# A change to a kernel

A Trainium2 kernel in raw Bass. Each change is traced through the code before it is run; then its result is given, and at the end why.

## The inputs

From the reference program:

~~~python
kernel_name = 'mk_seq_preln_d1_jaxref_r2_5c68e9'
_drawn_inputs = setup_inputs
def setup_inputs(seed: int=0):
    np.random.seed(seed)
    _w = jnp.asarray
    def _L0_attn_setup():
        import jax, jax.numpy as jnp
        import numpy as np
        import math
        B, N, E, D = (4, 4096, 512, 64)
        key = jax.random.key(seed)
        kx, kq, kk, kv, ko = jax.random.split(key, 5)
        x = jax.random.normal(kx, (B, N, E), dtype=jnp.float32)
        wq = jnp.sign(jax.random.normal(kq, (D, E), dtype=jnp.float32)) / math.sqrt(E)
        wk = jnp.sign(jax.random.normal(kk, (D, E), dtype=jnp.float32)) / math.sqrt(E)
        wv = jnp.sign(jax.random.normal(kv, (D, E), dtype=jnp.float32)) / math.sqrt(E)
        wo = jnp.sign(jax.random.normal(ko, (E, D), dtype=jnp.float32)) / math.sqrt(D)
        return {'x': x, 'wq': wq, 'wk': wk, 'wv': wv, 'wo': wo}
    _L0_attn_in = _L0_attn_setup()
    def _L0_ffn_setup():
        import jax, jax.numpy as jnp
        import numpy as np
        EPS = 1e-06
        SINKHORN_ITERS = 8
        def _sinkhorn(logits, num_iters=SINKHORN_ITERS, eps=EPS):
            t = jnp.log(jnp.clip(logits, eps, None))
            for _ in range(num_iters):
                t = t - jax.nn.logsumexp(t, axis=-2, keepdims=True)
                t = t - jax.nn.logsumexp(t, axis=-1, keepdims=True)
            return jnp.exp(t)
        key = jax.random.key(seed)
        k1, k2, k3 = jax.random.split(key, 3)
        b, n, d, e, h = (4, 2048, 512, 8, 1)
        x = jax.random.normal(k1, (b, n, d), dtype=jnp.float32)
        gate_w = jax.random.normal(k2, (h, d, e), dtype=jnp.float32) * d ** (-0.5)
        experts = jax.random.normal(k3, (e, d, d), dtype=jnp.float32) * d ** (-0.5)
        return {'x': x, 'gate_w': gate_w, 'experts': experts}
    _L0_ffn_in = _L0_ffn_setup()
    _d = {'L0_attn_x': _L0_attn_in['x'], 'L0_attn_wq': _L0_attn_in['wq'], 'L0_attn_wk': _L0_attn_in['wk'], 'L0_attn_wv': _L0_attn_in['wv'], 'L0_attn_wo': _L0_attn_in['wo'], 'L0_ffn_gate_w': _L0_ffn_in['gate_w'], 'L0_ffn_experts': _L0_ffn_in['experts']}
    _x0 = _d['L0_attn_x']
    _d['L0_attn_x'] = jax.random.normal(jax.random.fold_in(jax.random.key(seed), 1), (8, 4096, 512), dtype=_x0.dtype)
    del _x0
    return _d
def setup_inputs(seed=0):
    import zlib
    import numpy as np
    out = dict(_drawn_inputs(seed))
    spreads = {}
    factors = {'L0_ffn_gate_w': 32.529, 'L0_ffn_experts': 31.91}
    for name, (base, spread) in spreads.items():
        noise = np.random.default_rng([zlib.crc32(name.encode()), seed]).standard_normal(out[name].shape)
        drawn = base * np.exp(spread * noise) if base else spread * noise
        out[name] = jnp.asarray(drawn.astype(out[name].dtype))
    for name, factor in factors.items():
        out[name] = (out[name] * factor).astype(out[name].dtype)
    return out
~~~

## The kernel

This version passes the check below. Parts that the changes do not touch are left out, as marked.

~~~python
from contextlib import ExitStack
def linear_attention_moe_kernel(nc, x, wq, wk, wv, wo, gate_w, experts, out):
    import concourse.bass as bass
    from concourse import mybir
    F32, F16, I32 = mybir.dt.float32, mybir.dt.float16, mybir.dt.int32
    ALU, ACT, AX = mybir.AluOpType, mybir.ActivationFunctionType, mybir.AxisListType
    P = 128
    B, N, E = x.shape
    D = wq.shape[0]
    X = experts.shape[0]
    CH = E // P
    TB = N // P
    K = B * TB
    GT = 4
    GB = TB // GT
    NG = B * GB
    RING = GB + 4
    CAP = N // X
    LN_EPS, CLIP_EPS, ITERS = 1e-5, 1e-6, 8
    OUT_SCALE = (3.0 / D) ** 0.5
    SY, SW, SQ, SGATE, SLOG, SX = 64.0, 256.0, 64.0, 16.0, 1.0 / 16, 16.0
# ... lines 22 to 28 stand in the diff
        def sb(name, shape, dt):
            return ctx.enter_context(nc.sbuf_tensor(name, shape, dt))
        def pb(name, shape, dt):
# ... lines 32 to 37 stand in the diff
        e_hi = big[:, 0:HE].bitcast(F16).rearrange("p (x c n) -> p x c n", x=X, c=CH)
        e_lo = big[:, HE:2 * HE].bitcast(F16).rearrange("p (x c n) -> p x c n", x=X, c=CH)
# ... lines 40 to 43 left out
        qT_w = sb("qT", [P, max(2 * K * X, RING * GT * P // 2)], F32)
        qT = qT_w[:, 0:RING * GT * P // 2].bitcast(F16).rearrange("p (l t n) -> p l t n", l=RING, t=GT)
        y0 = sb("y0", [P, GT, E], F32)
        y_w = sb("y_pair", [P, GT * E], F32)
# ... lines 48 to 56 left out
        ident = sb("ident", [P, P], F32)
        ident16 = sb("ident16", [P, P], F16)
        zero16 = sb("zero16", [P, P], F16)
# ... lines 60 to 65 left out
        squares = sb("squares", [P, GT, E], F16)
        vpe = sb("vpe", [P, GT], F32)
        rstd = sb("rstd", [P, GT], F32)
        rs = sb("rs", [P, 2, GT], F32)
# ... lines 70 to 76 stand in the diff
        wall = big[0:D, 0:3 * E].rearrange("p (m e) -> p m e", m=3)
        wod = big[:, 3 * E:4 * E].rearrange("p (c r d) -> p c r d", c=CH, r=2)
        gw = big[:, 4 * E:4 * E + CH * X].rearrange("p (c j) -> p c j", c=CH)
        gwc = big[:, 5 * E:5 * E + CH * X].rearrange("p (c j) -> p c j", c=CH)
        inv_e = sb("inv_e", [P, P], F32)
        BX, KX = B * X, K * X
# ... lines 83 to 110 stand in the diff
        tot = sb("tot", [P, X], F32)
        nt_f = sb("nt_f", [P, X], F32)
        nt_i = sb("nt_i", [P, X], I32)
        cum = sb("cum", [P, X], F32)
        start = sb("start", [P, X], F32)
# ... lines 116 to 132 stand in the diff
        o_v = out.rearrange("b (p g t) e -> b g p t e", p=P, t=GT)
        s_w = sem("weights_loaded")
# ... lines 135 to 167 left out
        s_dve = sem("vector_chain")
        s_const2 = sem("constants2_made")
# ... lines 170 to 177 stand in the diff
        s_sc = [sem(f"scattered{i}") for i in range(4)]
        s_fbn = sem("row_stats_done")
# ... lines 180 to 189 left out
        class Chain:
            def __init__(self, eng, sem):
                self.eng, self.sem, self.n = eng, sem, 0
            def __call__(self, ins, rounds=0):
                self.n += 1
                ins.then_inc(self.sem, 1)
                self.eng.wait_ge(self.sem, rounds + self.n)
                self.eng.nop(nofuse=True)
        def by_tile(a):
# ... lines 199 to 205 stand in the diff
                body(g, True, False)
            with eng.Fori(1, B) as step:
                if start:
                    start(step)
                with eng.Fori(0, GB) as g:
# ... lines 211 to 263 left out
        def _(pool):
# ... lines 265 to 274 left out
            for m in (ident, ident16):
                pool.affine_select(out=m[:, :], in_=m[:, :], compare_op=ALU.not_equal, fill=1.0, base=0,
                                   pattern=[[-1, P]], channel_multiplier=1).then_inc(s_const, 1)
            def rstd_of_group(L, h, first=False):
# ... lines 279 to 294 left out
                nc.gpsimd.tensor_tensor(nmr[:, h], nm[:, :], rs[:, h], ALU.mult).then_inc(s_rs, 1)
                nc.gpsimd.tensor_tensor(sd0[:, bass.ts(L, GT)], vpe[:, :], rstd[:, :], ALU.mult).then_inc(s_sd, 1)
            def rstd1_of_group(M):
                pool.wait_ge(s_sq, (M + 2) * GT)
                pool.wait_ge(s_r1, M + 1)
                pool.nop(nofuse=True)
                nc.gpsimd.tensor_scalar(vpe1[:, :], ssq1[:, :], 1.0 / E, LN_EPS, ALU.mult, ALU.add).then_inc(s_pool1, 1)
                pool.wait_ge(s_pool1, M + 1)
                pool.nop(nofuse=True)
# ... lines 304 to 321 stand in the diff
            rstd_of_group(1, 1, True)
            with pool.Fori(1, GB // 2 + 1) as j:
                for h in range(2):
                    rstd_of_group(j * 2 + h, h)
            with pool.Fori(GB // 2 + 1, NG // 2 + 1) as j:
                for h in range(2):
                    rstd_of_group(j * 2 + h, h)
# ... lines 329 to 334 stand in the diff
                nc.gpsimd.tensor_scalar(f, f, SX, None, ALU.mult).then_inc(s_el, 1)
                pool.wait_ge(s_el, 2 * j + 1)
                nc.gpsimd.tensor_tensor(e_lo[:, j], f, e_hi[:, j], ALU.subtract).then_inc(s_el, 1)
            pool.wait_ge(s_el, 2 * X)
            nc.gpsimd.memset(big[:, half:half + 8 * E], 0.0).then_inc(s_zero, 1)
            nc.gpsimd.memset(idx_s[:, :], int(EMPTY)).then_inc(s_zero, 1)
# ... lines 341 to 344 left out
            pool.wait_ge(s_table, 3)
            nq = pool.value_load(nq_i[0:1, 0:1], min_val=1, max_val=TILES // 4)
            def gather(i, n):
                nc.gpsimd.tensor_copy(idx_g[:, i:i + 1], table[:, bass.ts(n, 1)]).then_inc(s_idx, 1)
            def gather_rows(i):
                pool.indirect_dma_start(xg[:, i], None, rows,
                                        bass.IndirectOffsetOnAxis(ap=idx_g[:, i:i + 1], axis=0),
                                        bounds_check=B * N - 1, oob_is_err=False).then_inc(s_ga[i], 16)
            def row_rstd(i, n):
# ... lines 354 to 365 left out
                nc.gpsimd.tensor_tensor(nmr[:, 0, i:i + 1], nm[:, i:i + 1], rs[:, 0, i:i + 1], ALU.mult).then_inc(s_frs, 1)
# ... lines 367 to 402 left out
        def _(act):
# ... lines 404 to 432 left out
            def body(L, h, a1, a2):
                k = L * GT
                M = L - GB
                m = M * GT
                def square(i):
                    if a2:
# ... lines 439 to 442 left out
                        nc.scalar.activation(squares[:, i], xr[:, M % RING, i], ACT.Square, bias=nmean1[:, i:i + 1],
                                             accum_out=ssq1[:, i:i + 1]).then_inc(s_sq, 1)
                def qkv_high(i):
                    act.wait_ge(s_qkv, k + i + 1)
                    nc.scalar.activation(qkv[:, i, :, 0, :], p_qkv[i % 2][:, 0:3 * D].rearrange("p (m d) -> p m d", m=3),
                                         ACT.Copy, scale=SQ / (SY * SW)).then_inc(s_qh, 1)
                def copy_qT(i):
                    act.wait_ge(s_qt, k + i + 1)
                    act.nop(nofuse=True)
                    nc.scalar.activation(qT[:, L % RING, i], p_qT16, ACT.Copy).then_inc(s_qc, 1)
# ... lines 453 to 462 left out
            act.sem_inc(s_sq, GT)
# ... lines 464 to 470 left out
            with act.Fori(1, B) as step:
                energy(step)
                with act.Fori(0, GB // 2) as g:
                    for h in range(2):
                        body(step * GB + g * 2 + h, h, True, True)
            energy(B)
            with act.Fori(0, GB) as g:
                body(g + B * GB, 0, False, True)
# ... lines 479 to 484 stand in the diff
                act.wait_ge(s_frs, n + 1)
                nc.scalar.activation(y0[:, i], xg[:, i], ACT.Identity, bias=nmr[:, 0, i:i + 1],
                                     scale=rs[:, 0, i:i + 1]).then_inc(s_fy, 1)
            def row_high(i, n):
                act.wait_ge(s_fT, n + 1)
                nc.scalar.activation(y_hi[:, i], p_xT[i % 2][:, :], ACT.Copy).then_inc(s_fhi, 1)
# ... lines 491 to 501 left out
        def _(dve):
            for h in range(2):
                dve.wait_ge(s_setup_a, h + 1)
                for c in range(2):
                    ins = nc.vector.scalar_tensor_tensor(
                        w_lo[:, 2 * h + c, 0:3 * D], bank[h][:, c * 3 * D:(c + 1) * 3 * D], SW,
                        w_hi[:, 2 * h + c, 0:3 * D], ALU.mult, ALU.subtract)
                ins.then_inc(s_setup_v, 1)
# ... lines 510 to 513 left out
            nc.vector.tensor_tensor(gwc, gw, bank[3][:, 0:X].unsqueeze(1).to_broadcast([P, CH, X]),
                                    ALU.subtract).then_inc(s_setup_v, 1)
# ... lines 516 to 531 left out
            def body(L, h, a1, a2):
                k = L * GT
                M = L - GB
# ... lines 535 to 547 left out
                def add(i):
                    if a2:
# ... lines 550 to 552 left out
                        nc.vector.scalar_tensor_tensor(xr[:, M % RING, i], p_out[i % 2][:, :], 1.0 / SQ,
                                                       xr[:, M % RING, i], ALU.mult, ALU.add,
                                                       accum_out=sum1[:, i:i + 1]).then_inc(s_x1, 1)
# ... lines 556 to 586 left out
            with dve.Fori(1, B) as step:
                energy(step)
                with dve.Fori(0, GB // 2) as g:
                    for h in range(2):
                        body(step * GB + g * 2 + h, h, True, True)
            energy(B)
            with dve.Fori(0, GB) as g:
# ... lines 594 to 600 stand in the diff
            def rows_(a):
                return a.unsqueeze(2).to_broadcast([P, K, X])
            def sums(a):
                return V.tensor_reduce(part[:, :].rearrange("p (b j) -> p b j", b=B),
                                       a.rearrange("p (b t j) -> p b j t", b=B, j=X), AX.X, ALU.add)
# ... lines 606 to 612 stand in the diff
            chain(V.tensor_tensor(tiles(A), tiles(A), rows_(r1[:, :]), ALU.mult))
            chain(V.tensor_scalar(G, A, 1.0 / (SY * SGATE), CLIP_EPS, ALU.mult, ALU.max))
            with dve.Fori(0, ROUNDS) as r:
                n0 = chain.n
                sums(G).then_inc(s_part, 1)
                dve.wait_ge(s_sum, r + 1)
                chain(V.reciprocal(inv[:, :], total), r * 5)
                chain(V.tensor_tensor(by_tile(G), by_tile(G), to_tiles(inv[:, :]), ALU.mult), r * 5)
                chain(V.tensor_reduce(row[:, :], tiles(G), AX.X, ALU.add), r * 5)
                chain(V.reciprocal(row_r[:, :], row[:, :]), r * 5)
# ... lines 623 to 719 stand in the diff
                dve.wait_ge(s_ga[i], q * 16 + 16)
                dve.nop(nofuse=True)
                V.bn_stats(stats[:, 0, i], xg[:, i]).then_inc(s_fbn, 1)
                dve.wait_ge(s_fbn, n + 1)
                dve.nop(nofuse=True)
                V.bn_aggr(mv[:, 0, i], stats[:, 0, i]).then_inc(s_fmv, 1)
            def row_rest(i, n):
                dve.wait_ge(s_fhi, n + 1)
                V.tensor_tensor(y_lo[:, i], p_xT[i % 2][:, :], y_hi[:, i], ALU.subtract).then_inc(s_flo, 1)
# ... lines 729 to 731 left out
            with dve.Fori(0, TILES // 4) as q:
                with dve.If(q < nq):
                    for i in range(4):
# ... lines 735 to 739 left out
                        V.scalar_tensor_tensor(yo[:, i], p_out[i % 2][:, :], 1.0 / (SY * SX), xg[:, i],
                                               ALU.mult, ALU.add).then_inc(s_fin, 1)
# ... lines 742 to 745 left out
        def _(pe):
            pe.sem_inc(s_lo, 2)
            pe.sem_inc(s_ql, 2)
            pe.sem_inc(s_qc, 1)
            pe.sem_inc(s_x1, 2)
            pe.sem_inc(s_fin, 2)
            pe.wait_ge(s_const, 2)
            pe.wait_ge(s_w, 16 * 6)
            for h in range(2):
                for c in range(2):
                    for m in range(3):
                        ins = nc.tensor.transpose(bank[h][:, c * 3 * D + m * D:c * 3 * D + (m + 1) * D],
# ... lines 758 to 785 left out
            def transpose(n, i):
                pe.wait_ge(s_y, n + 1)
                for c in range(CH):
                    ins = nc.tensor.transpose(p_xT[i % 2][:, c * P:(c + 1) * P], y0[:, i, c * P:(c + 1) * P],
                                              ident[:, :])
                ins.then_inc(s_T, 1)
            def body(L, a1, a2):
                k = L * GT
                M = L - GB
# ... lines 795 to 803 left out
                def project(i):
                    pe.wait_ge(s_ql, k + i + 1)
                    pe.nop(nofuse=True)
                    if a1:
                        pe.wait_ge(s_lo, k + i + 3)
                        for c in range(CH):
# ... lines 810 to 812 left out
                            ins = nc.tensor.matmul(p_qkv[i % 2][:, 0:NC], y_lo[:, i, f], w_hi[:, c], start=False,
                                                   stop=c == CH - 1)
                    if a2:
                        for g, first in ((g_hi, True), (g_lo, False)):
                            ins = nc.tensor.matmul(p_qkv[i % 2][:, NC:NC + X], qT[:, M % RING, i], g[:, E:E + X],
                                                   start=first, stop=not first)
                    ins.then_inc(s_qkv, 1)
# ... lines 820 to 841 left out
            with pe.Fori(1, B) as step:
                energy(step)
                zero_energy(True)
                with pe.Fori(0, GB) as g:
                    body(step * GB + g, True, True)
                zero_energy(False).then_inc(s_en, 1)
# ... lines 848 to 877 stand in the diff
            def row_transpose(i, n):
                pe.wait_ge(s_fy, n + 1)
                for c in range(CH):
                    ins = nc.tensor.transpose(p_xT[i % 2][:, c * P:(c + 1) * P], y0[:, i, c * P:(c + 1) * P], ident[:, :])
                ins.then_inc(s_fT, 1)
            row_transpose(0, 0)
            with pe.Fori(0, TILES // 4) as q:
                with pe.If(q < nq):
                    for i in range(4):
# ... lines 887 to 891 left out
                        for c in range(CH):
# ... lines 893 to 895 left out
                            ins = nc.tensor.matmul(p_out[i % 2][:, :], y_lo[:, i, f], e_hi[:, j, c], start=False,
                                                   stop=c == CH - 1)
                        ins.then_inc(s_fmm, 1)
# ... lines 899 to 918 left out
~~~

## The check

Each version is built for the chip and then run in the instruction-level simulator with its race detector on. The run must end, and the outputs must be finite and agree with the reference within bounds. A version can fail by a data race, a semaphore race, a deadlock, NaN or inf, wrong values, a read of memory that it has not written, or a refusal by the build. The simulator fills memory that was never written with NaN and refuses most reads of bytes that still belong to an earlier tile.

## Change 1, to the kernel above

~~~diff
--- before.py
+++ after.py
@@ -22,7 +22,9 @@
     NC = 3 * D + X
     TILES = -(-(K + X) // 4) * 4
     TABLE = TILES + 4
-    HALF = TABLE
+    WIN = CAP // P + 1
+    WX = WIN * X
+    HT = TB // 2
     EMPTY = float(1 << 20)
     ctx = ExitStack()
     with ctx:
@@ -32,6 +34,7 @@
             return ctx.enter_context(nc.psum_tensor(name, shape, dt))
         def sem(name):
             return ctx.enter_context(nc.semaphore(name))
+        ROUNDS, BITS, BB = ITERS, 30, 5
         big = sb("big", [P, RING * GT * E], F32)
         xr = big[:, :].rearrange("p (l t e) -> p l t e", l=RING, t=GT)
         HE = X * CH * E // 2
@@ -70,7 +73,8 @@
         nm = sb("nm", [P, GT], F32)
         nmr = sb("nmr", [P, 2, GT], F32)
         mhalf = sb("mhalf", [P, GT], F32)
-        lg = sb("lg", [P, K + TB, 2 * X], F32)
+        LG = max(K + TB, (2 * P + 6 * WX) * HT // (4 * X) + 1)
+        lg = sb("lg", [P, LG, 2 * X], F32)
         bank = [pb(f"bank{i}", [P, 512], F32) for i in range(8)]
         p_xT, p_qkv, p_out, p_en, p_qT = bank[0:2], bank[2:4], bank[4:6], bank[6], bank[7]
         p_qT16 = p_qT[:, 0:P // 2].bitcast(F16)
@@ -83,28 +87,44 @@
         gates = sb("gates", [P, KX], F32)
         work_a = sb("work_a", [P, KX], F32)
         work_b, work_c = qT_w[:, 0:KX], qT_w[:, KX:2 * KX]
-        work_d, work_e = y0[:, :, :].rearrange("p i e -> p (i e)")[:, 0:KX], y_w[:, 0:KX]
+        work_d = y0[:, :, :].rearrange("p i e -> p (i e)")[:, 0:KX]
+        g_halves = gates[:, :].rearrange("p (b h t j) -> p h t b j", b=B, h=2, t=HT)
+        g_order = work_a[:, :].rearrange("p (t h b j) -> p t h b j", t=HT, h=2, b=B)
+        gT = y_w[0:2 * BX, 0:HT * P]
         sd0 = sb("sd0", [P, K + 2 * GT], F32)
         r1 = sb("r1", [P, K], F32)
         row = sb("row", [P, K], F32)
         row_r = sb("row_r", [P, K], F32)
+        m_max = sb("m_max", [P, K], F16)
         pos_i = sb("pos_i", [P, K], I32)
         lo_i = sb("lo_i", [P, K], I32)
         hi_i = sb("hi_i", [P, K], I32)
-        lo_f = sb("lo_f", [P, K], F32)
-        hi_f = sb("hi_f", [P, K], F32)
-        tok_a = sb("tok_a", [P, K], F32)
-        tok_b = sb("tok_b", [P, K], F32)
+        lo16 = sb("lo16", [P, K], F16)
+        hi16 = sb("hi16", [P, K], F16)
+        tok_a = sb("tok_a", [P, B], F32)
+        tok_b = sb("tok_b", [P, TB], F16)
         part = sb("part", [P, BX], F32)
         inv = sb("inv", [P, BX], F32)
-        thr = sb("thr", [P, BX], I32)
-        cand = sb("cand", [P, BX], I32)
-        more = sb("more", [P, BX], I32)
-        bit_f = sb("bit_f", [P, 1], F32)
-        bit_i = sb("bit_i", [P, 1], I32)
+        pair = sb("pair", [P, P], F32)
+        bits_f = sb("bits_f", [P, BITS + 1], F32)
+        bits_i = sb("bits_i", [P, BITS + 1], I32)
+        cand = sb("cand", [P, 1], I32)
+        cand_x = sb("cand_x", [P, 1], I32)
+        fail = sb("fail", [P, 1], I32)
+        cnt = sb("cnt", [P, 1], F32)
+        need1 = sb("need1", [P, 1], F32)
+        spread = sb("spread", [P, 2, P], F32)
+        thr_need = sb("thr_need", [P, 2, BX], F32)
+        prev = sb("prev", [P, BX], F32)
+        excl = sb("excl", [P, BX], F32)
+        base_i = sb("base_i", [P, BX], I32)
+        tile_i = sb("tile_i", [P, BX], I32)
+        off_i = sb("off_i", [P, BX], I32)
+        tile_f = sb("tile_f", [P, BX], F32)
+        off_f = sb("off_f", [P, BX], F32)
         need = sb("need", [P, BX], F32)
         lim = sb("lim", [P, BX], F32)
-        ev = sb("ev", [P, X], F32)
+        win_x = sb("win_x", [P, X], F32)
         one1 = sb("one1", [P, 1], F32)
         ones1 = sb("ones1", [P, P], F32)
         before = sb("before", [P, P], F32)
@@ -116,17 +136,27 @@
         corr = sb("corr", [P, X], F32)
         nq_f = sb("nq_f", [P, 1], F32)
         nq_i = sb("nq_i", [P, 1], I32)
-        iota_l = sb("iota_l", [P, P], F16)
         iota_t = sb("iota_t", [P, TABLE], F16)
+        iota_l = squares[:, :, :].rearrange("p i e -> p (i e)")[:, 0:P * HT].rearrange("p (l t) -> p l t", l=P)
+        iota_c = sb("iota_c", [P, WX, HT], F16)
+        mask_a = sb("mask_a", [P, X], F32)
+        mask_b = sb("mask_b", [P, X], F32)
+        mask = sb("mask", [P, X], F32)
+        win_f = sb("win_f", [P, X], F32)
+        win_s = sb("win_s", [P, 1], F32)
+        scale_s = sb("scale_s", [P, 1], F32)
+        sel = sb("sel", [P, X * B], F32)
+        dest = sb("dest", [P, B], F32)
         et_f = sb("et_f", [P, 2, TABLE], F32)
         et_i = sb("et_i", [P, TABLE], I32)
-        tb_f = sb("tb_f", [P, TABLE], F32)
-        tr_f = sb("tr_f", [P, TABLE], F32)
-        tx_f = sb("tx_f", [P, TABLE], F32)
+        empty = sb("empty", [P, TABLE], F32)
         table = sb("table", [P, TABLE], I32)
-        oh_l = sb("oh_l", [P, GT, P], F16)
-        oh_a = sb("oh_a", [P, GT, TABLE], F16)
-        oh_b = sb("oh_b", [P, GT, TABLE], F16)
+        lg16 = lg[:, :, :].rearrange("p k j -> p (k j)").bitcast(F16)
+        oh_l = lg16[:, 0:2 * P * HT].rearrange("p (h l t) -> p h l t", h=2, l=P)
+        oh_w = lg16[:, 2 * P * HT:2 * P * HT + 4 * WX * HT].rearrange("p (h q c t) -> p h q c t", h=2, q=2, c=WX)
+        eq_w = lg16[:, 2 * P * HT + 4 * WX * HT:2 * P * HT + 6 * WX * HT].rearrange("p (h c t) -> p h c t", h=2, c=WX)
+        win_list = sb("win_list", [P, B, P], F16)
+        oh_t = work_c[:, 0:B * TABLE // 2].bitcast(F16).rearrange("p (b n) -> p b n", b=B)
         idx_g = sb("idx_g", [P, GT], I32)
         idx_s = sb("idx_s", [P, GT], I32)
         x_v = x.rearrange("b (p g t) e -> b g p t e", p=P, t=GT)
@@ -170,8 +200,19 @@
         s_sd = sem("deviations_done")
         s_part = sem("parts_of_sum_done")
         s_sum = sem("sum_done")
+        s_gates = sem("gates_done")
+        s_go = sem("gates_ordered")
+        s_gt = sem("gates_transposed")
+        s_gc = sem("gates_copied")
+        s_cnt = sem("count_parts_done")
+        s_tot = sem("count_done")
+        s_eq = sem("window_one_hots_done")
+        s_ea = sem("window_one_hots_scaled")
         s_oh = sem("one_hots_done")
         s_list = sem("one_hots_summed")
+        s_wl = sem("window_list_copied")
+        s_dest = sem("places_of_windows_done")
+        s_tab = sem("table_summed")
         s_table = sem("table_done")
         s_zero = sem("gather_places_zeroed")
         s_ga = [sem(f"gathered{i}") for i in range(4)]
@@ -199,7 +240,6 @@
             return a.rearrange("p (b t j) -> p b t j", b=B, j=X)
         def to_tiles(a):
             return a.rearrange("p (b j) -> p b j", b=B).unsqueeze(2).to_broadcast([P, B, TB, X])
-        ROUNDS, BITS = ITERS, 30
         block = ctx.enter_context(nc.Block())
         def steps(eng, body, start=None):
             with eng.Fori(0, GB) as g:
@@ -304,18 +344,38 @@
                 nc.gpsimd.tensor_tensor(r1[:, bass.ts(M, GT)], vpe1[:, :], mhalf[:, :], ALU.pow).then_inc(s_r1, 1)
             nc.gpsimd.memset(one1[:, :], 1.0)
             nc.gpsimd.memset(ones1[:, :], 1.0)
-            nc.gpsimd.iota(ev[:, :], [[1, X]], base=1, channel_multiplier=0, allow_small_or_imprecise_dtypes=True)
-            nc.gpsimd.iota(iota_l[:, :], [[1, P]], base=0, channel_multiplier=0, allow_small_or_imprecise_dtypes=True)
-            nc.gpsimd.iota(iota_t[:, :], [[1, TABLE]], base=0, channel_multiplier=0,
-                           allow_small_or_imprecise_dtypes=True)
-            nc.gpsimd.iota(tok_a[:, :], [[P, B], [0, TB]], base=0, channel_multiplier=1,
-                           allow_small_or_imprecise_dtypes=True)
-            nc.gpsimd.iota(tok_b[:, :], [[0, B], [1, TB]], base=1, channel_multiplier=0,
-                           allow_small_or_imprecise_dtypes=True)
+            I = dict(allow_small_or_imprecise_dtypes=True)
+            nc.gpsimd.iota(win_x[:, :], [[P * WIN, X]], base=0, channel_multiplier=0, **I)
+            nc.gpsimd.iota(iota_t[:, :], [[1, TABLE]], base=0, channel_multiplier=0, **I)
+            nc.gpsimd.iota(iota_c[:, :, :], [[1, WX], [0, HT]], base=0, channel_multiplier=0, **I)
+            nc.gpsimd.iota(tok_a[:, :], [[P, B]], base=0, channel_multiplier=1, **I)
+            nc.gpsimd.iota(tok_b[:, :], [[1, TB]], base=1, channel_multiplier=0, **I)
+            nc.gpsimd.iota(win_f[:, :], [[-WIN, X]], base=0, channel_multiplier=1, **I)
+            for r in range(BITS):
+                nc.gpsimd.memset(bits_f[:, r:r + 1], float(1 << (BITS - 1 - r)))
+            nc.gpsimd.memset(bits_f[:, BITS:BITS + 1], 0.0)
+            nc.gpsimd.memset(mask_a[:, :], 1.0)
+            nc.gpsimd.memset(mask_b[:, :], 1.0)
+            nc.gpsimd.memset(pair[:, :], 0.0)
             nc.gpsimd.memset(before[:, :], 1.0).then_inc(s_const2, 1)
             pool.wait_ge(s_const2, 1)
             pool.affine_select(out=before[:, :], in_=before[:, :], compare_op=ALU.is_gt, fill=0.0, base=0,
-                               pattern=[[1, P]], channel_multiplier=-1).then_inc(s_const2, 1)
+                               pattern=[[1, P]], channel_multiplier=-1)
+            for q, m in enumerate((mask_a, mask_b)):
+                pool.affine_select(out=m[:, :], in_=m[:, :], compare_op=ALU.is_ge, fill=0.0, base=-q * WX,
+                                   pattern=[[-WIN, X]], channel_multiplier=1)
+            nc.gpsimd.tensor_copy(bits_i[:, :], bits_f[:, :])
+            pool.affine_select(out=pair[:, :], in_=pair[:, :], compare_op=ALU.not_equal, fill=1.0, base=0,
+                               pattern=[[-1, P]], channel_multiplier=1).then_inc(s_const2, 1)
+            pool.wait_ge(s_const2, 2)
+            for q, m in enumerate((mask_a, mask_b)):
+                pool.affine_select(out=m[:, :], in_=m[:, :], compare_op=ALU.is_ge, fill=0.0, base=q * WX + WIN - 1,
+                                   pattern=[[WIN, X]], channel_multiplier=-1)
+            pool.affine_select(out=pair[:, :], in_=pair[:, :], compare_op=ALU.not_equal, fill=1.0, base=BX,
+                               pattern=[[-1, P]], channel_multiplier=1).then_inc(s_const2, 1)
+            pool.wait_ge(s_const2, 3)
+            pool.affine_select(out=pair[:, :], in_=pair[:, :], compare_op=ALU.not_equal, fill=1.0, base=-BX,
+                               pattern=[[-1, P]], channel_multiplier=1).then_inc(s_const2, 1)
             pool.sem_inc(s_r1, 1)
             rstd_of_group(0, 0, True)
             pool.wait_ge(s_sd, 1)
@@ -329,6 +389,7 @@
                     rstd1_of_group(j * 2 + h - GB - 2)
             with pool.Fori(NG - GB, NG) as M:
                 rstd1_of_group(M)
+            nc.gpsimd.iota(iota_l, [[1, P], [0, HT]], base=0, channel_multiplier=0, **I).then_inc(s_const2, 1)
             for j in range(X):
                 pool.wait_ge(s_eh, j + 1)
                 f = e_f[:, j % (X // 2)]
@@ -479,6 +540,25 @@
             for j in range(X):
                 act.wait_ge(s_ex, 16 if j < X // 2 else 32)
                 nc.scalar.activation(e_hi[:, j], e_f[:, j % (X // 2)], ACT.Copy, scale=SX).then_inc(s_eh, 1)
+            act.wait_ge(s_gates, 1)
+            for q in range(4):
+                for h in range(2):
+                    t = slice(q * HT // 4, (q + 1) * HT // 4)
+                    ins = nc.scalar.activation(g_order[:, t, h], g_halves[:, h, t], ACT.Copy)
+                ins.then_inc(s_go, 1)
+            for q in range(4):
+                act.wait_ge(s_gt, q + 1)
+                w = HT * P // 4
+                nc.scalar.activation(gT[:, q * w:(q + 1) * w], bank[1 + q][0:2 * BX, 0:w], ACT.Copy).then_inc(s_gc, 1)
+            with act.Fori(0, B) as b:
+                for h in range(2):
+                    act.wait_ge(s_eq, b * 2 + h + 1)
+                    act.wait_ge(s_list, b * 2 + h + 1)
+                    act.nop(nofuse=True)
+                    nc.scalar.activation(oh_w[:, h, 0], eq_w[:, h], ACT.Copy, scale=tok_a[:, bass.ds(b, 1)]).then_inc(s_ea, 1)
+                act.wait_ge(s_list, b * 2 + 4)
+                act.nop(nofuse=True)
+                nc.scalar.activation(win_list[0:2 * WX, bass.ds(b, 1)], bank[1][0:2 * WX, 0:P], ACT.Copy).then_inc(s_wl, 1)
             act.wait_ge(s_table, 3)
             nq = act.value_load(nq_i[0:1, 0:1], min_val=1, max_val=TILES // 4)
             def row_y(i, n):
@@ -594,7 +674,7 @@
                 body(g + B * GB, 0, False, True)
             chain = Chain(dve, s_dve)
             V = nc.vector
-            A, Bw, Cw, Dw, Ew = work_a[:, :], work_b, work_c, work_d, work_e
+            A, Bw, Cw, Dw = work_a[:, :], work_b, work_c, work_d
             G = gates[:, :]
             def tiles(a):
                 return a.rearrange("p (k j) -> p k j", j=X)
@@ -606,7 +686,7 @@
             total = bank[0][:, 0:BX]
             dve.wait_ge(s_sd, NG + 2)
             dve.wait_ge(s_r1, NG + 1)
-            dve.wait_ge(s_const2, 2)
+            dve.wait_ge(s_const2, 5)
             chain(V.tensor_tensor(tiles(A), lg[:, 0:K, 0:X], rows_(sd0[:, 0:K]), ALU.mult))
             chain(V.scalar_tensor_tensor(tiles(A), lg[:, TB:TB + K, X:2 * X], SY * SGATE / (SQ * SLOG), tiles(A),
                                          ALU.mult, ALU.add))
@@ -623,97 +703,141 @@
                 chain(V.tensor_tensor(tiles(G), tiles(G), rows_(row_r[:, :]), ALU.mult), r * 5)
                 assert chain.n - n0 == 5
             chain.n += (ROUNDS - 1) * 5
-            V.memset(thr[:, :], 0)
-            chain(V.memset(bit_f[:, :], float(1 << (BITS - 1))))
-            chain(V.tensor_copy(bit_i[:, :], bit_f[:, :]))
-            with dve.Fori(0, BITS) as r:
+            V.engine_nop().then_inc(s_gates, 1)
+            T2 = 2 * BX
+            junk = qT_w[0:T2, KX:KX + HT * P // 2].bitcast(F16)
+            c_f = cand[0:T2].bitcast(F32)
+            total1 = bank[5][0:T2, 0:1]
+            chain(V.tensor_copy(cand[:, :], bits_i[:, 0:1]))
+            dve.wait_ge(s_gc, 4)
+            with dve.Fori(0, BITS // BB) as r:
                 n0 = chain.n
-                chain(V.tensor_tensor(cand[:, :], thr[:, :], bit_i[:, :].to_broadcast([P, BX]), ALU.bitwise_or), r * 6)
-                chain(V.tensor_tensor(by_tile(A), by_tile(G), to_tiles(cand[:, :].bitcast(F32)), ALU.is_ge), r * 6)
-                sums(A).then_inc(s_part, 1)
-                dve.wait_ge(s_sum, ROUNDS + r + 1)
-                chain(V.tensor_scalar(more[:, :], total, CAP - 0.5, bit_f[:, :], ALU.is_ge, ALU.mult), r * 6)
-                chain(V.tensor_tensor(thr[:, :], thr[:, :], more[:, :], ALU.bitwise_or), r * 6)
-                chain(V.tensor_scalar(bit_f[:, :], bit_f[:, :], 0.5, None, ALU.mult), r * 6)
-                chain(V.tensor_copy(bit_i[:, :], bit_f[:, :]), r * 6)
-                assert chain.n - n0 == 6
-            chain.n += (BITS - 1) * 6
+                for i in range(BB):
+                    V.tensor_scalar(junk, gT, c_f, 0.0, ALU.is_ge, ALU.add, accum_out=cnt[0:T2]).then_inc(s_cnt, 1)
+                    b0, b1 = bass.ds(r * BB + i, 1), bass.ds(r * BB + i + 1, 1)
+                    chain(V.tensor_tensor(cand_x[:, :], cand[:, :], bits_i[:, b1], ALU.bitwise_xor), r * 3 * BB)
+                    dve.wait_ge(s_tot, r * BB + i + 1)
+                    dve.nop(nofuse=True)
+                    chain(V.tensor_scalar(fail[0:T2], total1, CAP - 0.5, bits_f[0:T2, b0], ALU.is_lt, ALU.mult), r * 3 * BB)
+                    chain(V.tensor_tensor(cand[0:T2], cand_x[0:T2], fail[0:T2], ALU.bitwise_xor), r * 3 * BB)
+                assert chain.n - n0 == 3 * BB
+            chain.n += (BITS // BB - 1) * 3 * BB
+            V.tensor_scalar(junk, gT, c_f, 0.0, ALU.is_gt, ALU.add, accum_out=cnt[0:T2]).then_inc(s_cnt, 1)
+            V.tensor_scalar(spread[0:BX, 0], ones1[0:BX, :], c_f[0:BX], None, ALU.mult)
+            dve.wait_ge(s_tot, BITS + 1)
+            chain(V.tensor_scalar(need1[0:BX], total1[0:BX], -1.0, float(CAP), ALU.mult, ALU.add))
+            V.tensor_scalar(spread[0:BX, 1], ones1[0:BX, :], need1[0:BX], None, ALU.mult).then_inc(s_cnt, 1)
             def by_row(a):
-                return a.rearrange("p (b j t) -> p b t j", b=B, j=X)
-            def in_rows(a):
+                return a.rearrange("p (b t j) -> p b j t", b=B, j=X)
+            def rows3(a):
+                return a.rearrange("p (b j t) -> p b j t", b=B, j=X)
+            def rows2(a):
                 return a.rearrange("p (r t) -> p r t", t=TB)
-            threshold = to_tiles(thr[:, :].bitcast(F32))
-            above, equal, prefix = A, Bw, Cw
-            chain(V.tensor_tensor(by_tile(above), by_tile(G), threshold, ALU.is_gt))
-            sums(above).then_inc(s_part, 1)
-            dve.wait_ge(s_sum, ROUNDS + BITS + 1)
-            chain(V.tensor_scalar(need[:, :], total, -1.0, float(CAP), ALU.mult, ALU.add))
-            chain(V.tensor_tensor(by_row(equal), by_tile(G), threshold, ALU.is_equal))
+            def of_row(a):
+                return a.unsqueeze(2).to_broadcast([P, BX, TB])
+            def of_row3(a):
+                return a.rearrange("p (b j) -> p b j", b=B).unsqueeze(3).to_broadcast([P, B, X, TB])
+            def f16(a):
+                b = a.bitcast(F16)
+                return b[:, 0:KX], b[:, KX:2 * KX]
+            def starts(scan):
+                ends = rows2(scan)[:, :, TB - 1]
+                V.tensor_copy(prev[:, 1:BX], ends[:, 0:BX - 1])
+                chain(V.memset(prev[:, 0:1], 0.0))
+                chain(V.tensor_tensor(part[:, :], ends, prev[:, :], ALU.subtract))
+                V.engine_nop().then_inc(s_part, 1)
+            (above, equal), (prefix, low), (flag, chosen) = f16(Bw), f16(Cw), f16(A)
+            for j in range(X):
+                V.tensor_scalar(rows3(flag)[:, :, j], by_row(G)[:, :, j], 0.5, 2.0 * (j + 1), ALU.is_gt, ALU.add)
+            dve.wait_ge(s_tot, BITS + 2)
+            chain(V.tensor_copy(thr_need[:, :, :], bank[5][:, 0:2 * BX].rearrange("p (a r) -> p a r", a=2)))
+            chain(V.tensor_tensor(rows3(equal), by_row(G), of_row3(thr_need[:, 0]), ALU.is_equal))
             chain(V.tensor_tensor_scan(prefix, one1[:, :].to_broadcast([P, KX]), equal, 0.0, ALU.mult, ALU.add))
-            chain(V.tensor_reduce(part[:, :], in_rows(equal), AX.X, ALU.add))
-            chain(V.tensor_tensor(lim[:, :], in_rows(prefix)[:, :, TB - 1], part[:, :], ALU.subtract))
-            chain(V.scalar_tensor_tensor(lim[:, :], lim[:, :], 1.0, need[:, :], ALU.add, ALU.add))
-            V.engine_nop().then_inc(s_part, 1)
-            dve.wait_ge(s_sum, ROUNDS + BITS + 2)
+            starts(prefix)
+            V.tensor_tensor(rows3(above), by_row(G), of_row3(thr_need[:, 0]), ALU.is_gt)
+            chain(V.scalar_tensor_tensor(lim[:, :], prev[:, :], 1.0, thr_need[:, 1], ALU.add, ALU.add))
+            dve.wait_ge(s_sum, ROUNDS + 1)
             chain(V.tensor_tensor(lim[:, :], lim[:, :], total, ALU.subtract))
-            chain(V.tensor_tensor(in_rows(prefix), in_rows(prefix), lim[:, :].unsqueeze(2).to_broadcast([P, BX, TB]),
-                                  ALU.is_lt))
-            chain(V.tensor_tensor(equal, equal, prefix, ALU.mult))
-            chosen = A
-            chain(V.tensor_tensor(by_tile(chosen), by_tile(above), by_row(equal), ALU.add))
-            score, active = Bw, Cw
-            chain(V.tensor_tensor(tiles(score), tiles(chosen), ev[:, :].unsqueeze(1).to_broadcast([P, K, X]), ALU.mult))
-            chain(V.tensor_reduce(row[:, :], tiles(score), AX.X, ALU.max))
-            chain(V.tensor_tensor(tiles(score), tiles(score), rows_(row[:, :]), ALU.is_equal))
-            chain(V.scalar_tensor_tensor(chosen, G, 0.5, chosen, ALU.is_gt, ALU.mult))
-            def by_expert(a):
-                return a.rearrange("p (j k) -> p k j", j=X)
-            chain(V.tensor_tensor(by_expert(active), tiles(score), tiles(chosen), ALU.mult))
-            prefix = Dw
+            chain(V.tensor_tensor(rows2(low), rows2(prefix), of_row(lim[:, :]), ALU.is_lt))
+            chain(V.tensor_tensor(low, low, equal, ALU.mult))
+            chain(V.tensor_tensor(chosen, above, low, ALU.add))
+            chain(V.tensor_tensor(chosen, chosen, flag, ALU.mult))
+            chain(V.tensor_reduce(m_max[:, :].rearrange("p (b t) -> p b t", b=B),
+                                  chosen.rearrange("p (b j t) -> p b t j", b=B, j=X), AX.X, ALU.max))
+            active, prefix = f16(Bw)
+            for j in range(X):
+                ins = V.tensor_scalar(rows3(active)[:, :, j], m_max[:, :].rearrange("p (b t) -> p b t", b=B),
+                                      2.0 * (j + 1) + 1.0, None, ALU.is_equal)
+            chain(ins)
             chain(V.tensor_tensor_scan(prefix, one1[:, :].to_broadcast([P, KX]), active, 0.0, ALU.mult, ALU.add))
-            chain(V.tensor_reduce(part[:, 0:X], active.rearrange("p (j k) -> p j k", j=X), AX.X, ALU.add))
-            V.engine_nop().then_inc(s_part, 1)
-            dve.wait_ge(s_sum, ROUNDS + BITS + 3)
-            chain(V.tensor_scalar(nt_i[:, :], bank[0][:, X:2 * X], P - 1.0, None, ALU.add))
+            starts(prefix)
+            dve.wait_ge(s_sum, ROUNDS + 2)
+            counts = bank[0][:, BX:2 * BX].rearrange("p (b j) -> p j b", b=B)
+            def xb(a):
+                return a[:, :].rearrange("p (j b) -> p j b", j=X)
+            V.tensor_reduce(tot[:, :], counts, AX.X, ALU.add)
+            chain(V.tensor_copy(xb(sel), counts))
+            chain(V.tensor_tensor_scan(excl[:, :], one1[:, :].to_broadcast([P, BX]), sel[:, :], 0.0, ALU.mult, ALU.add))
+            chain(V.tensor_tensor(excl[:, :], excl[:, :], sel[:, :], ALU.subtract))
+            chain(V.tensor_scalar(nt_i[:, :], tot[:, :], P - 1.0, None, ALU.add))
             chain(V.tensor_single_scalar(nt_i[:, :], nt_i[:, :], 7, ALU.arith_shift_right))
             chain(V.tensor_copy(nt_f[:, :], nt_i[:, :]))
             chain(V.tensor_tensor_scan(cum[:, :], one1[:, :].to_broadcast([P, X]), nt_f[:, :], 0.0, ALU.mult, ALU.add))
             chain(V.tensor_tensor(start[:, :], cum[:, :], nt_f[:, :], ALU.subtract))
             chain(V.tensor_scalar(nq_i[:, :], cum[:, X - 1:X], 1.0, 3.0, ALU.max, ALU.add))
             V.tensor_single_scalar(nq_i[:, :], nq_i[:, :], 2, ALU.arith_shift_right).then_inc(s_table, 1)
-            ends = prefix.rearrange("p (j k) -> p j k", j=X)[:, :, K - 1]
-            chain(V.tensor_tensor(corr[:, :], part[:, 0:X], ends, ALU.subtract))
-            chain(V.scalar_tensor_tensor(corr[:, :], start[:, :], float(P), corr[:, :], ALU.mult, ALU.add))
-            chain(V.tensor_tensor(corr[:, :], corr[:, :], bank[0][:, 0:X], ALU.add))
-            def experts_(a):
-                return a.rearrange("p (j k) -> p j k", j=X)
-            chain(V.tensor_tensor(experts_(prefix), experts_(prefix), corr[:, :].unsqueeze(2).to_broadcast([P, X, K]),
-                                  ALU.add))
-            chain(V.tensor_tensor(prefix, prefix, active, ALU.mult))
-            chain(V.tensor_reduce(row[:, :], by_expert(prefix), AX.X, ALU.add))
+            chain(V.scalar_tensor_tensor(corr[:, :], start[:, :], float(P), xb(excl)[:, :, 0], ALU.mult, ALU.subtract))
+            chain(V.tensor_tensor(xb(base_i), xb(excl), corr[:, :].unsqueeze(2).to_broadcast([P, X, B]), ALU.add))
+            V.tensor_single_scalar(tile_i[:, :], base_i[:, :], 7, ALU.arith_shift_right)
+            chain(V.tensor_single_scalar(off_i[:, :], base_i[:, :], P - 1, ALU.bitwise_and))
+            V.tensor_copy(tile_f[:, :], tile_i[:, :])
+            chain(V.tensor_tensor(xb(off_f), xb(off_i), win_x[:, :].unsqueeze(2).to_broadcast([P, X, B]), ALU.add))
+            chain(V.tensor_tensor(lim[:, :], bank[0][:, 0:BX], prev[:, :], ALU.subtract))
+            chain(V.tensor_tensor(lim[:, :].rearrange("p (b j) -> p j b", b=B), lim[:, :].rearrange("p (b j) -> p j b", b=B),
+                                  xb(off_f), ALU.add))
+            places = A
+            chain(V.tensor_tensor(rows2(places), rows2(prefix), of_row(lim[:, :]), ALU.add))
+            chain(V.tensor_tensor(places, places, active, ALU.mult))
+            chain(V.tensor_reduce(row[:, :].rearrange("p (b t) -> p b t", b=B),
+                                  places.rearrange("p (b j t) -> p b t j", b=B, j=X), AX.X, ALU.add))
             chain(V.tensor_scalar(pos_i[:, :], row[:, :], -1.0, None, ALU.add))
             V.tensor_single_scalar(lo_i[:, :], pos_i[:, :], P - 1, ALU.bitwise_and)
             chain(V.tensor_single_scalar(hi_i[:, :], pos_i[:, :], 7, ALU.arith_shift_right))
-            V.tensor_copy(lo_f[:, :], lo_i[:, :])
-            chain(V.tensor_copy(hi_f[:, :], hi_i[:, :]))
+            V.tensor_copy(lo16[:, :], lo_i[:, :])
+            chain(V.tensor_copy(hi16[:, :], hi_i[:, :]))
+            dve.sem_inc(s_list, 2)
+            with dve.Fori(0, B) as b:
+                for h in range(2):
+                    n0 = chain.n
+                    tiles_h = bass.ds((b * 2 + h) * HT, HT)
+                    dve.wait_ge(s_list, b * 2 + h + 1)
+                    dve.nop(nofuse=True)
+                    V.tensor_tensor(eq_w[:, h], iota_c[:, :, :], hi16[:, tiles_h].unsqueeze(1).to_broadcast([P, WX, HT]),
+                                    ALU.is_equal).then_inc(s_eq, 1)
+                    V.tensor_tensor(oh_l[:, h], iota_l, lo16[:, tiles_h].unsqueeze(1).to_broadcast([P, P, HT]), ALU.is_equal)
+                    dve.wait_ge(s_eq, b * 2 + h + 1)
+                    V.tensor_tensor(oh_w[:, h, 1], eq_w[:, h], tok_b[:, h * HT:(h + 1) * HT].unsqueeze(1).to_broadcast([P, WX, HT]),
+                                    ALU.mult).then_inc(s_oh, 1)
             chain(V.memset(et_f[:, 0], 0.0))
             for j in range(1, X):
                 chain(V.scalar_tensor_tensor(et_f[:, j % 2], iota_t[:, :], start[:, j:j + 1], et_f[:, (j + 1) % 2],
                                              ALU.is_ge, ALU.add))
             V.tensor_copy(et_i[:, :], et_f[:, (X - 1) % 2]).then_inc(s_table, 1)
-            with dve.Fori(0, K // GT) as r:
-                dve.wait_ge(s_list, r + 1)
-                for i in range(GT):
-                    k1 = bass.ts(r * GT + i, 1)
-                    V.tensor_scalar(oh_l[:, i], iota_l[:, :], lo_f[:, k1], None, ALU.is_equal)
-                    V.tensor_scalar(oh_a[:, i], iota_t[:, :], hi_f[:, k1], tok_a[:, k1], ALU.is_equal, ALU.mult)
-                    ins = V.tensor_scalar(oh_b[:, i], iota_t[:, :], hi_f[:, k1], tok_b[:, k1], ALU.is_equal, ALU.mult)
-                ins.then_inc(s_oh, 1)
-            dve.wait_ge(s_list, K // GT + 1)
-            chain(V.tensor_copy(tb_f[:, :], bank[2][:, 0:TABLE]))
-            chain(V.scalar_tensor_tensor(tr_f[:, :], bank[1][:, 0:TABLE], float(TB), tb_f[:, :], ALU.mult, ALU.add))
-            chain(V.tensor_scalar(tx_f[:, :], tb_f[:, :], 0.0, EMPTY + 1.0, ALU.is_equal, ALU.mult))
-            V.scalar_tensor_tensor(table[:, :], tr_f[:, :], -1.0, tx_f[:, :], ALU.add, ALU.add).then_inc(s_table, 1)
+            chain(V.tensor_tensor(mask[:, :], mask_a[:, :], mask_b[:, :], ALU.add))
+            chain(V.scalar_tensor_tensor(win_f[:, :], mask_b[:, :], -float(WX), win_f[:, :], ALU.mult, ALU.add))
+            chain(V.tensor_tensor(win_f[:, :], win_f[:, :], mask[:, :], ALU.mult))
+            chain(V.tensor_reduce(win_s[:, :], win_f[:, :], AX.X, ALU.add))
+            chain(V.scalar_tensor_tensor(mask_b[:, :], mask_a[:, :], float(TB), mask_b[:, :], ALU.mult, ALU.add))
+            chain(V.tensor_reduce(scale_s[:, :], mask_b[:, :], AX.X, ALU.add))
+            chain(V.tensor_tensor(xb(sel), xb(tile_f), mask[:, :].unsqueeze(2).to_broadcast([P, X, B]), ALU.mult))
+            chain(V.tensor_reduce(dest[:, :], sel[:, :].rearrange("p (j b) -> p b j", j=X), AX.X, ALU.add))
+            chain(V.tensor_scalar(dest[:, :], dest[:, :], win_s[:, :], None, ALU.add))
+            for b in range(B):
+                ins = V.tensor_scalar(oh_t[:, b], iota_t[:, :], dest[:, b:b + 1], scale_s[:, :], ALU.is_equal, ALU.mult)
+            ins.then_inc(s_dest, 1)
+            dve.wait_ge(s_tab, 1)
+            chain(V.tensor_scalar(empty[:, :], bank[2][:, 0:TABLE], 0.0, EMPTY + 1.0, ALU.is_equal, ALU.mult))
+            V.scalar_tensor_tensor(table[:, :], bank[2][:, 0:TABLE], -1.0, empty[:, :], ALU.add, ALU.add).then_inc(s_table, 1)
             dve.wait_ge(s_table, 3)
             nq = dve.value_load(nq_i[0:1, 0:1], min_val=1, max_val=TILES // 4)
             def row_stats(i, n, q):
@@ -848,30 +972,46 @@
             energy(B)
             with pe.Fori(0, GB) as g:
                 body(g + B * GB, False, True)
-            with pe.Fori(0, ROUNDS + BITS + 1) as r:
+            with pe.Fori(0, ROUNDS) as r:
                 pe.wait_ge(s_part, r + 1)
                 nc.tensor.matmul(bank[0][:, 0:BX], ones1[:, :], part[:, :], start=True, stop=True).then_inc(s_sum, 1)
-            pe.wait_ge(s_part, ROUNDS + BITS + 2)
+            for t in range(HT):
+                q, c = t // (HT // 4), t % (HT // 4)
+                if c == 0:
+                    pe.wait_ge(s_go, q + 1)
+                ins = nc.tensor.transpose(bank[1 + q][0:2 * BX, c * P:(c + 1) * P], g_order[:, t].rearrange("p h b j -> p (h b j)"), ident[:, :])
+                if c == HT // 4 - 1:
+                    ins.then_inc(s_gt, 1)
+            T2 = 2 * BX
+            with pe.Fori(0, BITS + 1) as r:
+                pe.wait_ge(s_cnt, r + 1)
+                pe.nop(nofuse=True)
+                nc.tensor.matmul(bank[5][0:T2, 0:1], pair[0:T2, 0:T2], cnt[0:T2], start=True, stop=True).then_inc(s_tot, 1)
+            pe.wait_ge(s_cnt, BITS + 2)
+            for a in range(2):
+                ins = nc.tensor.transpose(bank[5][:, a * BX:(a + 1) * BX], spread[0:BX, a], ident[0:BX, 0:BX])
+            ins.then_inc(s_tot, 1)
+            pe.wait_ge(s_part, ROUNDS + 1)
             nc.tensor.matmul(bank[0][:, 0:BX], before[:, :], part[:, :], start=True, stop=True).then_inc(s_sum, 1)
-            pe.wait_ge(s_part, ROUNDS + BITS + 3)
-            nc.tensor.matmul(bank[0][:, 0:X], before[:, :], part[:, 0:X], start=True, stop=True)
-            nc.tensor.matmul(bank[0][:, X:2 * X], ones1[:, :], part[:, 0:X], start=True, stop=True).then_inc(s_sum, 1)
-            def zero_list(start):
-                for n in (1, 2):
-                    for a in range(0, TABLE, P):
-                        w = min(P, TABLE - a)
-                        ins = nc.tensor.matmul(bank[n][:, a:a + w], zero16[:, :], zero16[:, 0:w],
-                                               start=start and a == 0, stop=not start and a + w == TABLE,
-                                               skip_group_check=True)
-                return ins
-            zero_list(True).then_inc(s_list, 1)
-            with pe.Fori(0, K // GT) as r:
-                pe.wait_ge(s_oh, r + 1)
-                for i in range(GT):
-                    for n, oh in ((1, oh_a), (2, oh_b)):
-                        ins = nc.tensor.matmul(bank[n][:, 0:TABLE], oh_l[:, i], oh[:, i], start=False, stop=False,
-                                               skip_group_check=True)
-                ins.then_inc(s_list, 1)
+            pe.wait_ge(s_part, ROUNDS + 2)
+            nc.tensor.matmul(bank[0][:, 0:BX], before[:, :], part[:, :], start=True, stop=True)
+            nc.tensor.matmul(bank[0][:, BX:2 * BX], ones1[:, :], part[:, :], start=True, stop=True).then_inc(s_sum, 1)
+            pe.sem_inc(s_wl, 1)
+            with pe.Fori(0, B) as b:
+                pe.wait_ge(s_wl, b + 1)
+                for h in range(2):
+                    pe.wait_ge(s_oh, b * 2 + h + 1)
+                    pe.wait_ge(s_ea, b * 2 + h + 1)
+                    for t in range(HT):
+                        ins = nc.tensor.matmul(bank[1][0:2 * WX, 0:P], oh_w[:, h, :, :, t].rearrange("p q c -> p (q c)"),
+                                               oh_l[:, h, :, t], start=h == 0 and t == 0, stop=h == 1 and t == HT - 1)
+                    ins.then_inc(s_list, 1)
+            pe.wait_ge(s_dest, 1)
+            pe.wait_ge(s_wl, B + 1)
+            for b in range(B):
+                ins = nc.tensor.matmul(bank[2][:, 0:TABLE], win_list[0:2 * WX, b], oh_t[0:2 * WX, b], start=b == 0,
+                                       stop=b == B - 1)
+            ins.then_inc(s_tab, 1)
             pe.wait_ge(s_table, 3)
             pe.wait_ge(s_el, 2 * X)
             nq = pe.value_load(nq_i[0:1, 0:1], min_val=1, max_val=TILES // 4)
~~~

### Trace

1. Diff in order.
 - Sizes: WIN=5, WX=40, HT=16 (B=8, TB=32, K=256, X=8, BX=64, KX=2048, TABLE=268).
 - Views: `lg` gets LG; `gT` lies in `y_w`, `g_order` in `work_a`, `iota_l` in `squares`, one-hots in `lg`, `oh_t` in `work_c`.
 - Tensors and semaphores: small tensors swapped; ten new semaphores.
 - Pool: new iotas, masks, `pair`; `s_const2` now reaches 5.
 - ACT: reorders gates, copies transposes from banks 1–4, scales window one-hots, copies `win_list` from bank 1.
 - DVE: threshold search on transposed gates, fp16 selection, windowed one-hots, `oh_t`, table from bank 2.
 - PE: transposes to banks 1–4, counts in bank 5, prefix sums in bank 0, lists in bank 1, table in bank 2.

2. Space. LG = max(288, 496*16/32+1 = 249) = 288, so `lg` is unchanged: 9216 fp16. Views need 4096 + 6*640 = 7936. `gT` is 2048 fp32, exactly `y_w`. `iota_l` is 2048 fp16, exactly `squares`. `oh_t` needs 2144 fp16 inside 4096. About 13.6 KB per partition goes and about 10.5 KB comes, so the total shrinks.

3. Pool constants. `before`'s memset follows those of `bits_f`, masks and `pair`; `pool.wait_ge(s_const2, 1)` precedes the selects. The diagonal of `pair` gives 2, the +64 one 3, the -64 one 4, with waits at 2 and 3 between; each mask's second select follows wait 2. Mask q=1 keeps p in 40+5j..44+5j. `iota_l` overwrites `squares`: can ACT still write there? The last `rstd1_of_group(63)` waits `s_sq` >= 65*4 = 260, which is the initial 4 plus 64*4, so every printed square is done. The iota gives 5, and DVE has `dve.wait_ge(s_const2, 5)`. PE and ACT use constants only after DVE signals, hence behind that wait.

4. Transposition. The normalising chain ends with a wait, then `s_gates` becomes 1. ACT may overwrite `work_a`, since DVE's uses of A before the signal are chained. Each `g_order[:, t]` is 2*8*8 = 128 columns; four transposes fill 512 fp32, one bank. `s_go` q+1 guards each read, `s_gt` q+1 each ACT copy, and DVE waits `s_gc` 4 before `gT`. Transposes write the input dtype uncast to PSUM, per the Trainium skill's PSUM page, so fp32 thresholds stay comparable with the original gates. Later `flag` writes to A come after `s_gc` 4, which implies the transposes have read it.

5. Search. Start `cand` = 2^29. Trip 0: junk count, `s_cnt` 1; PE sums halves through `pair` into bank 5, `s_tot` 1; DVE waits 1. `cand_x` turns on the next bit, `fail` carries the current bit when total < 511.5, and the xor removes it. Middle trip r=3,i=2: waits `s_tot` 18, `bits_f` column 17, `bits_i` column 18. Last: wait 30, columns 29 and 30; column 30 is 0, so nothing is added. Patterns below 2^30 are floats below 2, never NaN. Chain: 3 per trip, 15 per r, rounds offset r*15, then +75; consistent. Can `cnt` be overwritten before PE reads it? `s_tot` is waited first. Can bank 5 be overwritten while `fail` reads it? The next `s_cnt` follows the chained `fail`. Clean.

6. Thresholds to all partitions. The strict count raises `s_cnt` to 31; PE's 31 trips give `s_tot` 31. `need1` is chained, then `spread[...,1]` raises `s_cnt` to 32. `spread[...,0]` precedes the chained `need1` on strict-FIFO DVE. Two [64,128] transposes land in columns 0:64 and 64:128; `s_tot` 32 is what DVE waits.

7. Selection. `equal`, `prefix`, `low`, `above`, `flag`, `chosen` occupy fp16 halves of Bw, Cw, A. Does fp16 round a prefix? Each partition scans 2048 flags, and 2048 is exact. `lim` = prev+1+need-total makes `prefix < lim` the tie rank test. `m_max` = 2(j+1)+flag, matched to 2(j+1)+1, selects the highest expert and then the 0.5 test, as the removed `score` code did. `part` is rewritten only after `s_sum` 9. The second `starts` gives `s_part` 10; PE's two matmuls into disjoint bank 0 columns end with `s_sum` 10. The second `start=True` clears bits, not data, so columns 0:64 survive.

8. Places. `base_i` is 128 times the expert's `start` plus the tokens that the expert has in earlier batches, the place where row (b,j) starts; `off_f` = (base & 127) + 640j. A row has at most 512 tokens, so 127+512 = 639 fits 640. Unselected tokens give pos -1, hi -1, matching no `iota_c`. `places` is fp32 over A, whose halves are dead.

9. Windows. DVE adds 2 to `s_list`. b=0: waits 1 and 2 pass; b=1,h=0 waits 3, meaning PE finished (0,0); b=7,h=1 waits 16 = 2+14, finished (6,1). Could PE's increment meet an early wait? PE needs `s_oh`, issued after the `sem_inc`. ACT's scaled write waits `s_eq` and the same `s_list`; PE waits `s_oh` and `s_ea`. `eq_w[h]` is rewritten only after PE, itself after `s_ea`, so ACT has read it. ACT's copy waits 2b+4, the finish of both halves. PE's next b waits `s_wl` b+1 from an initial 1. No bank 1 conflict remains.

10. Operand forms. `oh_w[:, h, :, :, t]` has q stride 640 = 40*16, so (q c) merges at step 16 for 80 columns. ScalarE takes a per-partition pointer scale, per the Trainium skill's activation page. Destination `win_list[0:2 * WX, bass.ds(b, 1)]` keeps a length-1 dimension against a [80,128] source; equal element counts, though whether the builder insists on equal rank is not shown. The fp16 scan output is likewise unjudged by any printed line.

11. Table. `dest` = tile plus window index, at most 263+4 = 267. `tok_a` <= 1023 and `tok_b` <= 32 are exact in fp16; 32*1023+32 = 32768 is exact in fp32 PSUM. Token 0 yields 1, so 0 marks empty. `s_wl` 9 and `s_dest` 1 precede the matmuls, `s_tab` 1 precedes DVE's reads, and `s_table` counts nq, `et_i`, `table` = 3. `oh_t` overwrites the dead Cw. Bank 2's old reader finished at `s_gc` 4.

12. Weighing. No hazard or value fault was found. The riskiest new access is the double-buffered one-hot set in `lg`, shared by DVE, ACT and PE; `dve.wait_ge(s_list, b * 2 + h + 1)` closes it. What remains is a builder objection to the length-1 dimension or fp16 scans. The forecast is that the check should be met.

Verdict before the run: it passes the check (chance of passing: 80 in 100).

### Result

The version passed the check.

## Why change 1 passed

A near version was refused by the build:

~~~text
AssertionError: ran out of SBUF while allocating tensor oh_t (dt.float16[128, 8, 268]); need 4288B, have 4032B (base=225312, top=229344)
  line 1056, in kernel: linear_attention_moe_kernel(nc, *args)
  line 159, in linear_attention_moe_kernel: oh_t = sb("oh_t", [P, B, TABLE], F16)
  line 32, in sb: return ctx.enter_context(nc.sbuf_tensor(name, shape, dt))
~~~

From that version to this one:

~~~diff
--- before.py
+++ after.py
@@ -157,5 +157,5 @@
         eq_w = lg16[:, 2 * P * HT + 4 * WX * HT:2 * P * HT + 6 * WX * HT].rearrange("p (h c t) -> p h c t", h=2, c=WX)
         win_list = sb("win_list", [P, B, P], F16)
-        oh_t = sb("oh_t", [P, B, TABLE], F16)
+        oh_t = work_c[:, 0:B * TABLE // 2].bitcast(F16).rearrange("p (b n) -> p b n", b=B)
         idx_g = sb("idx_g", [P, GT], I32)
         idx_s = sb("idx_s", [P, GT], I32)
~~~

The easiest break was space. As its own tensor, `oh_t` needs 8*268*2 = 4288 bytes per partition. The message says 4032 were left (229344 - 225312), 256 too few, and the build stopped at that allocation. That rule comes from the message.

In this version `oh_t = work_c[:, 0:B * TABLE // 2]` allocates nothing. It takes 1072 of `work_c`'s 2048 fp32 words, and only the two 16-byte index tensors follow in the printed lines.

The alias is sound only if those words are dead and stay untouched until PE has read them. `work_c` is Cw: `junk` lies there during the search, then `prefix` and `low`. The last reads of `low` are `chain(V.tensor_tensor(low, low, equal, ALU.mult))` and the chained add into `chosen` after it. The later `active, prefix = f16(Bw)` moves off Cw. The writes of `oh_t` come much later on DVE, `ins.then_inc(s_dest, 1)` follows them, and PE has `pe.wait_ge(s_dest, 1)` before its matmuls. No printed line writes `work_c` between the two. The run passed in the simulator; no chip run is shown.

The trace in hindsight. Steps 2 and 11 decided it: the total shrinks, and "`oh_t` overwrites the dead Cw". Step 2's rough figures recount to 13,688 bytes removed and 10,596 added before padding, 3,092 net; a separate `oh_t` would have turned that into growth of 1,196.

Step 1 is false: "ten new semaphores". The diff adds eleven: eight from `s_gates` to `s_ea`, then `s_wl`, `s_dest` and `s_tab`.

Step 12 named the one-hot buffers in `lg` as riskiest; the near run shows that space was a tight place too. The result settles step 10's doubts: the builder accepted the length-1 dimension of `win_list` and the fp16 scan outputs. Step 3's claim about `squares` covers printed accesses only.

To carry over. When a change swaps many SBUF tensors in a nearly full kernel, sum the bytes removed and added, and for each new tensor laid over an old one find the old one's last read and the wait before the new one's reader.
